# A change to a kernel

A Trainium2 kernel in raw Bass. Each change is traced through the code before it is run; then its result is given, and at the end why.

## The inputs

From the reference program:

~~~python
kernel_name = 'mk_gnn_preln_d2_gnn_r8_91cdb6'
~~~

The reference program's inputs, by name, type and shape:

~~~text
x: float32 [6250, 128]
src: int32 [206250]
dst: int32 [206250]
edge_attr_50: float32 [206250, 50]
edge_type_3: int32 [206250]
node_type_3: int32 [6250]
L0_gnn_emb_table: float32 [3, 128]
L0_gnn_W: float32 [3, 128, 128]
L0_gnn_att_src: float32 [3, 128]
L0_gnn_att_dst: float32 [3, 128]
L0_gnn_bias: float32 [3, 128]
L1_gnn_fW1: float32 [50, 128]
L1_gnn_fb1: float32 [128]
L1_gnn_fW2: float32 [128, 128]
L1_gnn_fb2: float32 [128]
L1_gnn_dW: float32 [128, 128]
L1_gnn_db: float32 [128]
L1_gnn_uW1: float32 [128, 128]
L1_gnn_ub1: float32 [128]
L1_gnn_uW2: float32 [128, 128]
L1_gnn_ub2: float32 [128]
~~~

## The kernel

This version passes the check below. Parts that the changes do not touch are left out, as marked.

~~~python
import numpy as np
import concourse.bass as bass
from concourse import mybir
from contextlib import ExitStack
N, D, NT, RBF = 6250, 128, 3, 50
E = 206250
P = 128
CH = 6
UE = CH * P
SL = 6
NU = -(-E // (UE * SL)) * SL
TURNS = NU // SL
# ... lines 13 to 17 left out
KEYS = NT * W
G = 7
TILES = -(-N // P)
GROUPS = TILES // G
GN = G * P
# ... lines 23 to 25 left out
ROW = D + 1 + NT
# ... lines 27 to 30 left out
PIECES = 3 * NT
HALVES = ((0, 4), (4, G))
assert TILES % G == 0 and TQ <= P and GN // 2 <= 512
fp32, bf16 = mybir.dt.float32, mybir.dt.bfloat16
i32, u16 = mybir.dt.int32, mybir.dt.uint16
ALU, ACT, AX = mybir.AluOpType, mybir.ActivationFunctionType, mybir.AxisListType
def gather(eng, out, table, idx, done):
    eng.indirect_dma_start(out=out, out_offset=None, in_=table[:, :],
                           in_offset=bass.IndirectOffsetOnAxis(ap=idx, axis=0)).then_inc(done, 16)
class Held:
    def __init__(self, nc, ctx):
        sb = lambda name, shape, dt=fp32: ctx.enter_context(nc.sbuf_tensor(name, shape, dt))
        self.cst = sb("cst", [P, 3 * P + KEYS + 4])
        c = self.cst
        self.ident = c[:, 0:P]
# ... lines 46 to 48 left out
        self.kind = c[:, 3 * P + KEYS:3 * P + KEYS + 1]
        self.third = c[:, 3 * P + KEYS + 1:]
        self.dst = sb("dst", [P, NU, CH], u16)
        self.key = sb("key", [P, NU, CH], bf16)
        self.ubase = sb("ubase", [P, NU])
        self.base = sb("base", [P, NU])
        self.base_i = sb("base_i", [P, NU], i32)
        self.wide = sb("wide", [P, 1])
        self.narrow = sb("narrow", [P, 1])
        self.passes = sb("passes", [P, 1], i32)
        self.sweep = sb("sweep", [P, 1])
        self.plan = sb("plan", [P, NU, CH])
        self.first_x = self.plan[:, :, :].rearrange("p u c -> p (u c)")[:, 0:GN].rearrange("p (t f) -> p t f", t=G)
def constants():
    c = np.zeros((P, 3 * P + KEYS + 4), np.float32)
    c[:, 0:P] = np.eye(P)
    c[:, P:2 * P] = 1
    c[32, 2 * P:3 * P] = -1
    c[:, 3 * P:3 * P + KEYS] = np.arange(KEYS)
    c[:, 3 * P + KEYS] = np.arange(P) % NT
    for k in range(3):
        c[k * NT:(k + 1) * NT, 3 * P + KEYS + 1 + k] = 1
    return c
def prepare(nc, h, a, acc, state, typ, table, project, sources):
    with ExitStack() as ctx:
        sb = lambda name, shape, dt=fp32: ctx.enter_context(nc.sbuf_tensor("pr_" + name, shape, dt))
        pb = lambda name, n=1024: ctx.enter_context(nc.psum_tensor("pr_" + name, [P, n], fp32))
        sem = lambda name: ctx.enter_context(nc.semaphore("pr_" + name))
        raw = h.plan[:, :, :].bitcast(i32)
        ends = acc[0:TQ, 2, 4 * GN:4 * GN + 3 * UE].bitcast(i32).rearrange("u (q e) -> u q e", q=3)
        low, high = sb("low", [TQ, 3]), sb("high", [TQ, 3])
# ... lines 80 to 92 stand in the diff
             "row target back as leaky").split())
        block = ctx.enter_context(nc.Block())
# ... lines 95 to 114 stand in the diff
            sp.dma_start(ends[:, :, :], a["dst_by_unit"].rearrange("(q u) e -> u q e", q=3)).then_inc(ends_in, 16)
            sp.dma_start(raw[:, :, :], a["dst"][:, :, :]).then_inc(dst_in, 16)
# ... lines 117 to 125 stand in the diff
                    sp.wait_ge(s_dst, 1)
                    sp.dma_start(raw[:, :, :], a["edge_type_3"][:, :, :]).then_inc(typ_in, 16)
                if g:
                    store(g - 1)
            store(GROUPS - 2)
            store(GROUPS - 1)
            sp.wait_ge(ones_in, 16)
            sp.wait_ge(s_filled, 2)
            sp.wait_ge(s_leaky, GROUPS)
            for first in (0, 32):
# ... lines 136 to 169 stand in the diff
        @block.tensor
        def _(pe):
            def embeddings(g):
                pe.wait_ge(s_onehot, g + 1)
                if g == 0:
                    pe.wait_ge(s_pieces, 7)
# ... lines 176 to 208 stand in the diff
                last = nc.tensor.matmul(ps_s[:, 2 * t:2 * t + 2], wt[:, t, :], att[:, 2 * t:2 * t + 2], start=True, stop=True)
            last.then_inc(s_weights, 1)
# ... lines 211 to 241 stand in the diff
                act.wait_ge(s_var, g + 1)
                nc.scalar.activation(dev[:, :], moments[:, :, 1], ACT.Sqrt, bias=eps[:, :]).then_inc(s_dev, 1)
                if g > 1:
                    sources_of(g - 2)
                act.wait_ge(s_shift, g + 1)
                if g > 2:
                    act.wait_ge(out_done[g % 3], 16 * (g // 3))
# ... lines 249 to 259 stand in the diff
        def _(dve):
# ... lines 261 to 275 stand in the diff
                    last = nc.vector.bn_stats(stats[:, t, :], x[:, g % 2, t, :])
                last.then_inc(s_stats, 1)
                dve.wait_ge(s_stats, g + 1)
                for t in range(G):
                    last = nc.vector.bn_aggr(moments[:, t, :], stats[:, t, :])
                last.then_inc(s_var, 1)
                dve.wait_ge(s_dev, g + 1)
                nc.vector.reciprocal(inv[:, :], dev[:, :]).then_inc(s_inv, 1)
                dve.wait_ge(s_inv, g + 1)
                nc.vector.scalar_tensor_tensor(out=shift[:, :], in0=moments[:, :, 0], scalar=-1.0, in1=inv[:, :],
                                               op0=ALU.mult, op1=ALU.mult).then_inc(s_shift, 1)
            def split_embeddings():
                dve.wait_ge(emb_in, 16)
                dve.wait_ge(cst_in, 16)
                nc.vector.tensor_copy(piece[0][:, :], emb[:, :]).then_inc(s_pieces, 1)
                dve.wait_ge(s_pieces, 1)
                nc.vector.tensor_tensor(rest[:, :], emb[:, :], piece[0][:, :], ALU.subtract).then_inc(s_pieces, 1)
                dve.wait_ge(s_pieces, 2)
                nc.vector.tensor_copy(piece[1][:, :], rest[:, :]).then_inc(s_pieces, 1)
                dve.wait_ge(s_pieces, 3)
                nc.vector.tensor_tensor(rest[:, :], rest[:, :], piece[1][:, :], ALU.subtract).then_inc(s_pieces, 1)
                dve.wait_ge(s_pieces, 4)
                nc.vector.tensor_scalar(piece[2][:, :], rest[:, :], h.third[0:PIECES, 2:3], None, ALU.mult).then_inc(s_pieces, 1)
                for k in range(2):
                    dve.wait_ge(s_pieces, 5 + k)
                    nc.vector.scalar_tensor_tensor(out=piece[2][:, :], in0=piece[k][:, :], scalar=h.third[0:PIECES, k:k + 1], in1=piece[2][:, :],
                                                   op0=ALU.mult, op1=ALU.add).then_inc(s_pieces, 1)
            def weights():
                dve.wait_ge(s_weights, 1)
                nc.vector.tensor_copy(rows_w[:, 0:2 * NT].rearrange("p (k t) -> p k t", k=2),
# ... lines 306 to 314 stand in the diff
                dve.wait_ge(s_ends, 3)
                nc.vector.tensor_reduce(out=widest[:, :], in_=wide[:, :], op=ALU.max, axis=AX.X).then_inc(s_ends, 1)
            def windows():
                dve.wait_ge(s_spread, 1)
                nc.vector.tensor_copy(h.ubase[:, :], ps_t[:, 0:NU])
                nc.vector.tensor_reduce(out=top[:, :], in_=ps_t[:, NU:NU + TQ], op=ALU.max, axis=AX.X).then_inc(s_steps, 1)
                dve.wait_ge(s_steps, 1)
                nc.vector.tensor_scalar(h.wide[:, :], top[:, :], W - 0.5, None, ALU.is_gt).then_inc(s_steps, 1)
                dve.wait_ge(s_steps, 2)
                nc.vector.tensor_scalar(h.narrow[:, :], h.wide[:, :], -1.0, 1.0, ALU.mult, ALU.add)
                nc.vector.tensor_scalar(h.passes[:, :], h.wide[:, :], PASSES - 1.0, 1.0, ALU.mult, ALU.add)
            def leaky(g):
                dve.wait_ge(s_target, 2 * g + 2)
                own = state[32:32 + NT, 0, g * GN:(g + 1) * GN]
                nc.vector.scalar_tensor_tensor(out=own, in0=own, scalar=SLOPE, in1=own, op0=ALU.mult, op1=ALU.max).then_inc(s_leaky, 1)
            nc.vector.memset(h.sweep[:, :], 0.0).then_inc(s_const, 1)
            nc.vector.memset(eps[:, :], EPS).then_inc(s_const, 1)
            nc.vector.memset(rows_w[:, :], 0.0)
            moments_of(0)
            split_embeddings()
            for g in range(1, GROUPS):
                normalised(g - 1)
                if g == 1:
                    weights()
# ... lines 339 to 352 stand in the diff
def start_pass(nc, dve, h, r, steps, key_ready, begun, rel, typ=None, less_key=None):
    done = [0]
    def link(ins):
        done[0] += 1
        ins.then_inc(steps, 1)
        dve.wait_ge(steps, r * STEPS + done[0])
    link(nc.vector.tensor_tensor(h.base[:, :], h.ubase[:, :], h.narrow[:, :].to_broadcast([P, NU]), ALU.mult))
    link(nc.vector.tensor_tensor(h.base[:, :], h.base[:, :], h.sweep[:, :].to_broadcast([P, NU]), ALU.add))
    nc.vector.tensor_copy(h.base_i[:, :], h.base[:, :])
    link(nc.vector.tensor_tensor(rel, h.dst[:, :, :], h.base[:, :].unsqueeze(2).to_broadcast([P, NU, CH]), ALU.subtract))
    link(nc.vector.scalar_tensor_tensor(out=h.sweep[:, :], in0=h.wide[:, :], scalar=float(W), in1=h.sweep[:, :], op0=ALU.mult, op1=ALU.add))
    link(nc.vector.tensor_scalar(h.key[:, :, :], rel, -0.5, None, ALU.is_gt))
    link(nc.vector.scalar_tensor_tensor(out=h.key[:, :, :], in0=rel, scalar=W - 0.5, in1=h.key[:, :, :], op0=ALU.is_lt, op1=ALU.mult))
    if typ is not None:
        link(nc.vector.scalar_tensor_tensor(out=rel, in0=typ[:, :, :], scalar=float(W), in1=rel, op0=ALU.mult, op1=ALU.add))
    link(nc.vector.scalar_tensor_tensor(out=rel, in0=rel, scalar=1.0, in1=h.key[:, :, :], op0=ALU.add, op1=ALU.mult))
    if typ is None:
# ... lines 370 to 372 left out
    if less_key is not None:
        nc.vector.tensor_scalar(less_key, rel, -1.0, -STEP, ALU.add, ALU.mult).then_inc(key_ready, 1)
    else:
        nc.vector.tensor_scalar(h.key[:, :, :], rel, -1.0, None, ALU.add).then_inc(key_ready, 1)
# ... lines 377 to 380 left out
def bases(nc, engine, h, first, count):
    return nc.values_load_multi_w_load_instructions(h.base_i[0:1, bass.ds(first, count)], engines=[engine],
                                                    min_val=0, max_val=N,
                                                    skip_runtime_bounds_check_because="a destination is a node, a padding edge's is N")[1]
# ... lines 385 to 419 left out
class Carry:
    def __init__(self, sb, sem, width, project):
# ... lines 422 to 424 left out
        self.rows_in, self.list_in, self.carried = sem("rows_in"), sem("list_in"), sem("carried")
# ... lines 426 to 431 left out
    def collect(self, nc, sp, table, b, q):
        todo = range(q * P // (SPAN * LOADS), (q + 1) * P // (SPAN * LOADS))
        for first in range(todo[0], todo[-1] + 1, 8):
            part = range(first, min(first + 8, todo[-1] + 1))
            rows = nc.values_load_multi_w_load_instructions(
                self.lists[:, b, part[0]:part[-1] + 1], engines=[mybir.EngineType.SP], min_val=0, max_val=N - 1,
                skip_runtime_bounds_check_because="a source is a node")[1]
            for p, row in zip(part, rows):
                sp.dma_start(self.stage[p:p + 1, b, :], table[bass.ds(row, 1), :]).then_inc(self.rows_in, 16)
def load_indices(nc, sp, a, h, idx, idx_in, gathered, landed, carry, table, xg, xg_free, ahead=lambda r, i, v: None):
# ... lines 442 to 454 left out
    def span(r, t, b, first=False):
        for q in range(SPAN * LOADS):
# ... lines 457 to 466 left out
            carry.collect(nc, sp, table, 1 - b, q)
# ... lines 468 to 489 left out
def gather_units(pool, h, table, xg, width, idx, idx_in, gathered, xg_free, pool_turn, carry):
    with pool.Fori(0, pass_count(pool, h)) as r:
        def turn(i, first, count, carried=None):
            for s in range(count):
# ... lines 494 to 497 left out
                taken = carried is not None and s == CARRY_SLOT
                for c in range(CH - 1 if taken else chunks_of(i, s)):
                    k = s % LOAD * CH + c
                    gather(pool, xg[:, s, c, 0:width], table, idx[s // LOAD][:, k:k + 1], gathered[s])
# ... lines 502 to 514 left out
def attention_edges(nc, h, a, acc, state, typ, table, project, sources):
    with ExitStack() as ctx:
        sb = lambda name, shape, dt=fp32: ctx.enter_context(nc.sbuf_tensor("ae_" + name, shape, dt))
        pb = lambda name, n=512: ctx.enter_context(nc.psum_tensor("ae_" + name, [P, n], fp32))
        sem = lambda name: ctx.enter_context(nc.semaphore("ae_" + name))
        idx, idx_in = sources.idx, sources.idx_in
        xg = sb("xg", [P, XS, CH, ROW])
        oh3, pick = sb("oh3", [P, CH, NT], bf16), sb("pick", [P, CH, NT])
# ... lines 523 to 533 left out
        ps_tz, ps_c, ps_k, ps_a = (pb("ps_" + k) for k in "tz c k a".split())
# ... lines 535 to 540 left out
        gathered = [sem(f"gathered{s}") for s in range(XS)]
        carry = Carry(sb, sem, ROW, project)
        landed, pool_turn, steps, key_ready, begun, rise_zero = (
            sem(k) for k in "landed pool_turn steps key_ready begun rise_zero".split())
        (s_oh, s_pick, s_score, s_dst, s_raw, s_masked, s_upper, s_leaky, s_high, s_turned, s_highk, s_z, s_new, s_rise,
         s_less, s_rescale, s_sub, s_e, s_sum, s_by_key, s_back, s_scaled, s_den) = (sem("s_" + k) for k in (
             "oh pick score dst raw masked upper leaky high turned highk z new rise less rescale sub e sum by_key back scaled den").split())
        merged = sem("merged")
        den_out = [sem(f"den_out{t}") for t in range(NT)]
        block = ctx.enter_context(nc.Block())
        def kv(ap):
            return ap.rearrange("p (t n) -> p t n", t=NT)
# ... lines 553 to 555 left out
        def _(sp):
            project.load(sp, a)
            load_indices(nc, sp, a, h, idx, idx_in, gathered, landed, carry, table, xg, s_sum)
# ... lines 559 to 561 left out
            for t in range(NT):
                sp.wait_ge(den_out[t], 16)
        @block.gpsimd
        def _(pool):
            gather_units(pool, h, table, xg, ROW, idx, idx_in, gathered, s_sum, pool_turn, carry)
        @block.scalar
        def _(act):
            with act.Fori(0, pass_count(act, h)) as r:
# ... lines 570 to 574 left out
                def copy_sums(n, fresh):
                    if not fresh:
                        act.wait_ge(s_back, n - 1)
                    act.wait_ge(s_sum, n + XS)
                    nc.scalar.copy(by_key[:, :], ps_k[0:KEYS, 0:D + 1]).then_inc(s_by_key, 1)
# ... lines 580 to 582 left out
                def raw(n, s, fresh):
# ... lines 584 to 586 left out
                    act.wait_ge(s_score, n)
# ... lines 588 to 625 left out
        def _(pe):
# ... lines 627 to 629 left out
            with pe.Fori(0, pass_count(pe, h)) as r:
# ... lines 631 to 639 left out
                def back(n, fresh):
                    pe.wait_ge(s_by_key, n)
                    if not fresh:
                        pe.wait_ge(s_den, n - 1)
                    nc.tensor.transpose(ps_a[:, 0:KEYS], by_key[:, 0:D], h.ident[0:KEYS, 0:KEYS])
                    nc.tensor.matmul(ps_a[64:65, KEYS:2 * KEYS], by_key[:, D:D + 1], h.ident[0:KEYS, 0:KEYS], start=True, stop=True).then_inc(s_back, 1)
                def turned(n):
                    pe.wait_ge(s_high, n)
                    nc.tensor.transpose(ps_tz[0:KEYS, 0:P], high[:, :], h.ident).then_inc(s_turned, 1)
                def targets(n, base, fresh):
                    if not fresh:
                        pe.wait_ge(s_raw, n - 1)
                    nc.tensor.matmul(kv(ps_c[:, 0:KEYS]), h.ones[0:1, :], state[0:1, :, bass.ds(base, W)], start=True, stop=True).then_inc(s_dst, 1)
                def highest_row(n):
                    pe.wait_ge(s_highk, n)
                    nc.tensor.matmul(ps_z[0:65, 0:KEYS], high_k[:, :].to_broadcast([KEYS, 65]), h.ident[0:KEYS, 0:KEYS],
# ... lines 656 to 660 left out
                def turn(i, first, count):
                    base = bases(nc, mybir.EngineType.PE, h, i * SL, count)
                    for s in range(count):
# ... lines 664 to 671 left out
                        targets(n, base[s], first and s == 0)
                        if lag3:
                            sums(n - 3, s - 3, range(CH // 2, CH), False)
                            back(n - 3, first and s == 3)
                        if lag1:
                            turned(n - 1)
# ... lines 678 to 685 left out
                turned(n)
                back(n - 2, False)
# ... lines 688 to 690 left out
                back(n - 1, False)
                sums(n, last, range(REST_CH), False, REST_CH)
                back(n, False)
            pe.wait_ge(project.loaded, 48)
            pe.wait_ge(merged, 1)
            project.first(nc, acc, 0, 0)
            project.pair(nc, acc, 0)
            project.pair(nc, acc, 1)
        @block.vector
        def _(dve):
            nc.vector.memset(rise[:, :, :], 0.0).then_inc(rise_zero, 1)
            with dve.Fori(0, pass_count(dve, h)) as r:
                def types(unit):
                    of = typ[:, bass.ds(unit, 1), :].rearrange("p o c -> p (o c)")
                    nc.vector.tensor_tensor(oh3[:, :, :], of.unsqueeze(2).to_broadcast([P, CH, NT]),
                                            h.iota[:, 0:NT].unsqueeze(1).to_broadcast([P, CH, NT]), ALU.is_equal).then_inc(s_oh, 1)
                def score(n, s, i, carried, j):
# ... lines 708 to 710 left out
                    nc.vector.tensor_tensor(pick[:, :, :], oh3[:, :, :], xg[:, s % XS, :, D + 1:ROW], ALU.mult).then_inc(s_pick, 1)
                    dve.wait_ge(s_pick, n)
                    nc.vector.tensor_reduce(out=sc[:, s % 2, :], in_=pick[:, :, :], op=ALU.add, axis=AX.X).then_inc(s_score, 1)
                def mask(n, s):
                    dve.wait_ge(s_raw, n)
                    nc.vector.scalar_tensor_tensor(out=scores, in0=off[:, s % 2, :, :].rearrange("p (h c) k -> p h (c k)", h=2), scalar=-1.0,
                                                   in1=scores, op0=ALU.mult, op1=ALU.add).then_inc(s_masked, 1)
                def leaky(n, s):
                    dve.wait_ge(s_upper, n)
                    nc.vector.scalar_tensor_tensor(out=by_half[s % 3], in0=scores, scalar=SLOPE, in1=upper[:, :].rearrange("p (h k) -> p h k", h=2),
                                                   op0=ALU.mult, op1=ALU.add).then_inc(s_leaky, 1)
# ... lines 722 to 736 left out
                def subtract(n, s):
                    dve.wait_ge(s_less, n)
                    nc.vector.tensor_tensor(by_chunk[s % 3], by_chunk[s % 3], less_max[s % 2].unsqueeze(1).to_broadcast([P, CH, KEYS]),
                                            ALU.add).then_inc(s_sub, 1)
                def scale(n, s, base, fresh, final):
# ... lines 742 to 745 left out
                    nc.vector.tensor_tensor(acc[:, :, win], acc[:, :, win], kv(rescale[s % 2]), ALU.mult)
# ... lines 747 to 749 left out
                def add_sums(n, base, final):
# ... lines 751 to 753 left out
                    dve.wait_ge(s_back, n)
                    nc.vector.tensor_tensor(acc[:, :, win], acc[:, :, win], kv(ps_a[:, 0:KEYS]), ALU.add)
                    nc.vector.tensor_tensor(state[64:65, :, win], state[64:65, :, win], kv(ps_a[64:65, KEYS:2 * KEYS]), ALU.add).then_inc(s_den, 1)
                def step(n, s, i, unit, base, stages, fresh, carried=None, j=0, late=0):
# ... lines 758 to 760 left out
                    if look:
                        types(unit)
# ... lines 763 to 777 left out
                def turn(i, first, count, carried, j=0):
                    back = 0 if first else 4
                    base = bases(nc, mybir.EngineType.DVE, h, i * SL - back, count - 2 + back)
                    for s in range(count):
                        step(r * UNITS + i * SL + s + 1, s, i, i * SL + s, lambda k: base[s + back - k],
# ... lines 783 to 792 left out
            for t in range(1, NT):
                nc.vector.tensor_tensor(project.bias[:, 0, :], project.bias[:, 0, :], project.bias[:, t, :], ALU.add).then_inc(project.summed, 1)
                dve.wait_ge(project.summed, t)
PAIRS = ((0, 1), (2, 3), (4, 5), (6,))
class Project:
    def __init__(self, nc, ctx):
        sb = lambda name, shape: ctx.enter_context(nc.sbuf_tensor("pj_" + name, shape, fp32))
        self.w, self.dw, self.bias = sb("w", [P, NT, D]), sb("dw", [P, D]), sb("bias", [P, NT, D])
        shared = sb("den", [P, NT, P])
        self.den = shared[0:TILES, :, :]
        self.carry_turn = ctx.enter_context(nc.semaphore("pj_carry_turn"))
        self.row_lists = shared[64:65, 0:2, :].bitcast(i32)
        self.loaded, self.summed, self.first_in, self.firsts, self.pairs, self.moved = (
            ctx.enter_context(nc.semaphore("pj_" + k)) for k in "loaded summed first_in firsts pairs moved".split())
    def load(self, sp, a):
        sp.dma_start(self.w[:, :, :], a["L0_gnn_W"].rearrange("t i o -> i t o")).then_inc(self.loaded, 16)
        sp.dma_start(self.dw[:, :], a["L1_gnn_dW"][:, :]).then_inc(self.loaded, 16)
        sp.dma_start(self.bias[:, :, :], a["L0_gnn_bias"].rearrange("(o t) f -> o t f", o=1).to_broadcast([P, NT, D])).then_inc(self.loaded, 16)
    def part(self, j, t):
        k = j % G
        if t == 0:
            at = k // 4 * 512 + k % 4 * P
        else:
            at = 1024 + self.pair_of(j) % 2 * 512 + k % 2 * 2 * P + (t - 1) * P
        return self.ring[:, at:at + P]
    def pair_of(self, j):
        return len(PAIRS) * (j // G) + j % G // 2
    def product(self, nc, acc, j, t):
        return nc.tensor.matmul(self.part(j, t), acc[:, t, j * P:(j + 1) * P], self.w[:, t, :], start=True, stop=True)
    def first(self, nc, acc, g, half):
        for k in range(*HALVES[half]):
            last = self.product(nc, acc, g * G + k, 0)
        last.then_inc(self.firsts, 1)
    def pair(self, nc, acc, n):
        g, q = divmod(n, len(PAIRS))
        for k in PAIRS[q]:
            for t in range(1, NT):
                last = self.product(nc, acc, g * G + k, t)
        last.then_inc(self.pairs, 1)
class Sources:
    def __init__(self, nc, ctx, phase):
        self.idx = [ctx.enter_context(nc.sbuf_tensor(f"{phase}_idx{v}", [P, LOAD * CH], i32)) for v in range(LOADS)]
        self.idx_in = [ctx.enter_context(nc.semaphore(f"{phase}_idx_in{v}")) for v in range(LOADS)]
RUNS = ((0, 1), (2, 3), (4, 5, 6))
def part_counts():
    order = [(k, 0) for k in range(G)]
    order += [(g * G + k, t) for g in range(GROUPS) for run in RUNS for t in range(1, NT) for k in run]
    return {part: n + 1 for n, part in enumerate(order)}
def finish_attention(nc, h, a, acc, table, y, project, sources):
    with ExitStack() as ctx:
        sb = lambda name, shape, dt=fp32: ctx.enter_context(nc.sbuf_tensor("fa_" + name, shape, dt))
        pb = lambda name: ctx.enter_context(nc.psum_tensor("fa_" + name, [P, 1024], fp32))
        sem = lambda name: ctx.enter_context(nc.semaphore("fa_" + name))
        r, db = sb("r", [P, NT, TILES]), sb("db", [P, D])
# ... lines 847 to 850 left out
        ht = sb("ht", [P, GN])
        ps_h, ps_m = pb("ps_h"), pb("ps_m")
        ps_den = ps_m[:, 0:NT * TILES].rearrange("p (t j) -> p t j", t=NT)
        x_in, stored = ([sem(f"{k}{s}") for s in range(n)] for k, n in (("x_in", GROUPS), ("stored", 2)))
        (s_den, s_inverted, db_in, epsilon, s_bias, s_xb, s_scaled, s_part, s_stats, s_var,
         s_dev, s_inv, s_shift, s_relu, s_late, s_y, s_turned, s_ht, s_hd, s_hdc) = (sem(k) for k in (
             "den inverted db_in eps bias xb scaled part stats var dev inv shift relu late y turned ht hd hdc").split())
        parts = part_counts()
        block = ctx.enter_context(nc.Block())
        def rows(g):
            return x[:, g - 1, :, :] if g else h.first_x
        @block.sync
        def _(sp):
            def load_x(g):
                sp.dma_start(rows(g), a["x"][g, :, :, :]).then_inc(x_in[g], 16)
            def store(g, a0=0, a1=G, late=0):
                sp.wait_ge(s_hdc, g + 1 + late)
                sp.dma_start(table[g * GN + a0 * P:g * GN + a1 * P, :].rearrange("(t p) r -> p t r", p=P), hd[:, g % 2, a0:a1, :]).then_inc(stored[g % 2], 16)
            for g in range(1, 4):
                load_x(g)
            sp.dma_start(db[:, :], a["L1_gnn_db"].rearrange("(o f) -> o f", o=1).to_broadcast([P, D])).then_inc(db_in, 16)
# ... lines 872 to 876 left out
            for n, k in enumerate((1, 0)):
                store(GROUPS - 1, *HALVES[k], n)
# ... lines 879 to 881 left out
        def _(pool):
            def add_bias(g):
                if g:
                    pool.wait_ge(x_in[g], 16)
                else:
                    pool.wait_ge(project.first_in, 16)
                for a0, a1 in HALVES:
                    nc.gpsimd.tensor_tensor(rows(g)[:, a0:a1, :], rows(g)[:, a0:a1, :],
                                            project.bias[:, 0, :].unsqueeze(1).to_broadcast([P, a1 - a0, D]),
                                            ALU.add).then_inc(s_bias if g else s_xb, 1)
            def add_scaled(g):
                for k, (a0, a1) in enumerate(HALVES):
                    pool.wait_ge(s_bias, 2 * g - 1 + k)
                    pool.wait_ge(s_scaled, 2 * g - 1 + k)
                    nc.gpsimd.tensor_tensor(rows(g)[:, a0:a1, :], rows(g)[:, a0:a1, :], scaled[:, g % 2, a0:a1, :], ALU.add).then_inc(s_xb, 1)
            def add_relu(g):
                pool.wait_ge(s_relu, 2 * g + 2)
                nc.gpsimd.tensor_tensor(y[:, g, :, :], rows(g), relu[:, g % 2, :, :], ALU.add).then_inc(s_y, 1)
            pool.wait_ge(project.summed, NT - 1)
# ... lines 901 to 911 left out
        def _(pe):
            def first(g, k):
                if g == 1:
                    pe.wait_ge(s_part, max(parts[j, 0] for j in range(*HALVES[k])))
                else:
                    pe.wait_ge(s_scaled, 2 * (g - 1) - 1 + k)
                project.first(nc, acc, g, k)
            def pair(n):
                g, q = divmod(n - 2, len(PAIRS))
                pe.wait_ge(s_part, max(parts[g * G + k, NT - 1] for k in PAIRS[q]))
                project.pair(nc, acc, n)
            def turn(g, k):
                a0, a1 = HALVES[k]
# ... lines 925 to 930 left out
                for j in range(a0, a1):
                    last = nc.tensor.transpose(ps_h[:, j * P:(j + 1) * P], relu[:, g % 2, j, :], h.ident)
                last.then_inc(s_turned, 1)
            def messages(g, halves=(0, 1)):
                for n, k in enumerate(halves):
# ... lines 936 to 940 left out
                    for j in range(*HALVES[k]):
                        last = nc.tensor.matmul(ps_m[:, j * P:(j + 1) * P], ht[:, j * P:(j + 1) * P], project.dw[:, :], start=True, stop=True)
                    last.then_inc(s_hd, 1)
            for t in range(NT):
                last = nc.tensor.transpose(ps_den[:, t, :], project.den[:, t, :], h.ident[0:TILES, 0:TILES])
            last.then_inc(s_den, 1)
            project.first(nc, acc, 0, 1)
# ... lines 948 to 970 left out
        def _(act):
            def scale_first(g, k):
# ... lines 973 to 976 left out
                for j in range(*HALVES[k]):
                    last = nc.scalar.activation(scaled[:, g % 2, j, :], project.part(g * G + j, 0), ACT.Identity, scale=r[:, 0, g * G + j:g * G + j + 1])
# ... lines 979 to 982 left out
            for g in range(GROUPS):
# ... lines 984 to 993 left out
                for a0, a1 in HALVES[:2 if g < GROUPS - 1 else 1]:
                    for j in range(a0, a1):
                        last = nc.scalar.activation(relu[:, g % 2, j, :], rows(g)[:, j, :], ACT.Relu, bias=shift[:, j:j + 1], scale=inv[:, j:j + 1])
                    last.then_inc(s_relu, 1)
                for n, k in enumerate(order):
                    a0, a1 = HALVES[k]
# ... lines 1000 to 1002 left out
                    nc.scalar.copy(ht[:, a0 * P:a1 * P], ps_h[:, a0 * P:a1 * P]).then_inc(s_ht, 1)
        @block.vector
        def _(dve):
            def combine(g, run, kinds=range(1, NT)):
                for t in kinds:
                    for k in run:
                        j = g * G + k
                        half = 1 if k < HALVES[0][1] else 2
# ... lines 1011 to 1018 left out
                        nc.vector.scalar_tensor_tensor(out=rows(g)[:, k, :], in0=project.part(j, t), scalar=r[:, t, j:j + 1], in1=rows(g)[:, k, :],
                                                       op0=ALU.mult, op1=ALU.add).then_inc(s_part, 1)
            def store_messages(g):
# ... lines 1022 to 1024 left out
                nc.vector.tensor_tensor(hd[:, g % 2, :, :], ps_m[:, 0:GN].rearrange("p (t f) -> p t f", t=G),
                                        db[:, :].unsqueeze(1).to_broadcast([P, G, D]), ALU.add).then_inc(s_hdc, 1)
            def late_rows(g):
                a0, a1 = HALVES[1]
# ... lines 1029 to 1034 left out
                nc.vector.tensor_scalar(relu[:, g % 2, a0:a1, :], relu[:, g % 2, a0:a1, :], 0.0, None, ALU.max).then_inc(s_late, 1)
            def late_messages(g):
                dve.wait_ge(stored[g % 2], 16 * (g // 2))
                for n, k in enumerate((1, 0)):
                    a0, a1 = HALVES[k]
                    dve.wait_ge(s_hd, 2 * g + n + 1)
                    nc.vector.tensor_tensor(hd[:, g % 2, a0:a1, :], ps_m[:, a0 * P:a1 * P].rearrange("p (t f) -> p t f", t=a1 - a0),
                                            db[:, :].unsqueeze(1).to_broadcast([P, a1 - a0, D]), ALU.add).then_inc(s_hdc, 1)
            def group(g):
                for run in RUNS:
                    for k in run:
                        dve.wait_ge(s_part, parts[g * G + k, NT - 1])
# ... lines 1047 to 1084 left out
def convolution_edges(nc, h, a, acc, update, table, sources, project):
    with ExitStack() as ctx:
        sb = lambda name, shape, dt=fp32: ctx.enter_context(nc.sbuf_tensor("ce_" + name, shape, dt))
        pb = lambda name, n=1024: ctx.enter_context(nc.psum_tensor("ce_" + name, [P, n], fp32))
        sem = lambda name: ctx.enter_context(nc.semaphore("ce_" + name))
# ... lines 1090 to 1100 left out
        sem_landed = sem("landed")
        gathered = [sem(f"gathered{s}") for s in range(XS)]
        ea_in = [sem(f"ea_in{v}") for v in range(LOADS)]
        carry = Carry(sb, lambda name: sem("c_" + name), D, project)
        (w_in, pool_turn, steps, key_ready, begun, cleared, s_hid, s_act, s_flt, s_bias, s_msg, s_sum, s_acc) = (
            sem("c_" + k) for k in "w_in pool_turn steps key_ready begun cleared hid act flt bias msg sum acc".split())
        block = ctx.enter_context(nc.Block())
        @block.sync
        def _(sp):
            sp.dma_start(fw1[:, :], a["L1_gnn_fW1"][:, :]).then_inc(w_in, 16)
            sp.dma_start(fb1[:, :], a["L1_gnn_fb1"].rearrange("(f o) -> f o", o=1)).then_inc(w_in, 16)
            sp.dma_start(fw2[:, :], a["L1_gnn_fW2"][:, :]).then_inc(w_in, 16)
            sp.dma_start(fb2[:, :], a["L1_gnn_fb2"].rearrange("(o f) -> o f", o=1).to_broadcast([P, D])).then_inc(w_in, 16)
# ... lines 1114 to 1118 left out
            load_indices(nc, sp, a, h, sources.idx, sources.idx_in, gathered, sem_landed, carry, table, xg, s_msg, attributes)
        @block.scalar
        def _(act):
            act.wait_ge(w_in, 64)
# ... lines 1123 to 1136 left out
        def _(pe):
            pe.sem_inc(s_hid, XS)
            pe.wait_ge(w_in, 64)
            with pe.Fori(0, pass_count(pe, h)) as r:
# ... lines 1141 to 1148 left out
                def sums(n, s, fresh, count=CH):
                    if not fresh:
                        pe.wait_ge(s_acc, n - 2)
# ... lines 1152 to 1177 left out
        def _(dve):
            dve.sem_inc(s_msg, XS)
            nc.vector.memset(h.sweep[:, :], 0.0).then_inc(cleared, 1)
            nc.vector.memset(acc[:, :], 0.0).then_inc(cleared, 1)
            dve.wait_ge(cleared, 2)
            dve.wait_ge(w_in, 64)
            with dve.Fori(0, pass_count(dve, h)) as r:
                def one_hot(unit, s):
                    keys = h.key[:, bass.ds(unit, 1), :].rearrange("p o c -> p (o c)")
                    nc.vector.tensor_tensor(hot[:, s % 3, :, :], h.iota[:, 0:W].unsqueeze(1).to_broadcast([P, CH, W]),
                                            keys.unsqueeze(2).to_broadcast([P, CH, W]), ALU.is_equal)
                def messages(n, s, i, carried, j=0):
                    filt = ps_f[s % 2][:, 0:CH * D].rearrange("p (c f) -> p c f", c=CH)
                    dve.wait_ge(s_flt, n)
                    nc.vector.tensor_tensor(filt, filt, fb2[:, :].unsqueeze(1).to_broadcast([P, CH, D]), ALU.add).then_inc(s_bias, 1)
# ... lines 1193 to 1196 left out
                def merge(n, s, base, fresh):
                    dve.wait_ge(s_sum, n)
                    if not fresh:
                        dve.wait_ge(s_acc, n - 1)
                    win = bass.ds(base, W)
                    nc.vector.tensor_tensor(acc[:, win], acc[:, win], ps_a[s % 2][:, 0:W], ALU.add).then_inc(s_acc, 1)
                def turn(i, first, count, carried, j=0):
                    back = 0 if first else 4
# ... lines 1205 to 1221 left out
                dve.wait_ge(s_acc, n)
class Update:
    def __init__(self, nc, ctx):
        sb = lambda name, shape: ctx.enter_context(nc.sbuf_tensor("up_" + name, shape, fp32))
        self.w1, self.b1, self.w2, self.b2 = sb("w1", [D, D]), sb("b1", [D, 1]), sb("w2", [D, D]), sb("b2", [P, D])
        self.loaded = ctx.enter_context(nc.semaphore("up_loaded"))
    def load(self, sp, a):
# ... lines 1229 to 1231 left out
        sp.dma_start(self.b2[:, :], a["L1_gnn_ub2"].rearrange("(o f) -> o f", o=1).to_broadcast([P, D])).then_inc(self.loaded, 16)
def finish(nc, h, acc, update, y, out):
    with ExitStack() as ctx:
        sb = lambda name, shape, dt=fp32: ctx.enter_context(nc.sbuf_tensor("fi_" + name, shape, dt))
        pb = lambda name: ctx.enter_context(nc.psum_tensor("fi_" + name, [P, 1024], fp32))
        sem = lambda name: ctx.enter_context(nc.semaphore("fi_" + name))
        hid = sb("hid", [P, 2, GN])
        ps_u, ps_y = [pb(f"ps_u{s}") for s in range(2)], [pb(f"ps_y{s}") for s in range(2)]
        (out_done, s_u, s_hid, s_v, s_bias, s_y) = (sem(k) for k in "out_done u hid v bias y".split())
# ... lines 1241 to 1243 left out
        def _(sp):
            with sp.Fori(0, GROUPS) as g:
                sp.wait_ge(s_y, g + 1)
                sp.dma_start(out[bass.ds(g * GN, GN), :].rearrange("(t p) f -> p t f", p=P),
                             y[:, bass.ds(g, 1), :, :].rearrange("p o t f -> p (o t) f")).then_inc(out_done, 16)
            sp.wait_ge(out_done, 16 * GROUPS)
# ... lines 1250 to 1289 left out
        def _(dve):
            dve.wait_ge(update.loaded, 64)
            def add_bias(g):
                of = y[:, bass.ds(g, 1), :, :].rearrange("p o t f -> p (o t) f")
                nc.vector.tensor_tensor(of, of, update.b2[:, :].unsqueeze(1).to_broadcast([P, G, D]), ALU.add).then_inc(s_bias, 1)
            def add_update(g, s):
# ... lines 1296 to 1298 left out
                nc.vector.tensor_tensor(of, of, ps_y[s][:, 0:GN], ALU.add).then_inc(s_y, 1)
# ... lines 1300 to 1305 left out
def program(nc, a, out):
    table0 = nc.dram_tensor("table0", (NP, ROW), fp32).ap()
    table1 = nc.dram_tensor("table1", (NP, D), fp32).ap()
    with ExitStack() as ctx:
# ... lines 1310 to 1312 left out
        with ExitStack() as banks:
            with nc.sbuf_tensor("state", [P, NT, NW], fp32) as state, nc.sbuf_tensor("typ", [P, NU, CH], bf16) as typ:
# ... lines 1315 to 1319 left out
        update = Update(nc, ctx)
# ... lines 1321 to 1356 left out
~~~

## The check

Each version is built for the chip and then run in the instruction-level simulator with its race detector on. The run must end, and the outputs must be finite and agree with the reference within bounds. A version can fail by a data race, a semaphore race, a deadlock, NaN or inf, wrong values, a read of memory that it has not written, or a refusal by the build. The simulator fills memory that was never written with NaN and refuses most reads of bytes that still belong to an earlier tile.

## Change 1, to the kernel above

~~~diff
--- before.py
+++ after.py
@@ -80,13 +80,14 @@
         wide, widest, top = sb("wide", [TQ, 3]), sb("widest", [TQ, 1]), sb("top", [P, 1])
         wt, att, rows_w = project.w, sb("att", [P, 2 * NT]), sb("rows_w", [P, 64])
         emb, rest, piece = sb("emb", [PIECES, D]), sb("rest", [PIECES, D]), [sb(f"piece{k}", [PIECES, D], bf16) for k in range(3)]
-        nt_i, nt1h = sb("nt_i", [PIECES, GN], i32), sb("nt1h", [PIECES, GN], bf16)
+        nt_i = sb("nt_i", [PIECES, 2, GN], i32)
+        nt1h = sb("nt1h", [PIECES, GN], bf16), h.key[0:PIECES, :, :].rearrange("p u c -> p (u c)")[:, 0:GN]
         x, rows, xt = sb("x", [P, 2, G, D]), sb("rows", [P, 3, G, ROW]), sb("xt", [P, GN])
         stats, moments = sb("stats", [P, G, 6]), sb("moments", [P, G, 2])
         dev, inv, shift, eps, early = sb("dev", [P, G]), sb("inv", [P, G]), sb("shift", [P, G]), sb("eps", [P, 1]), sb("early", [P, 1])
         ps_e, ps_x, ps_s, ps_l, ps_t = pb("ps_e"), pb("ps_x"), pb("ps_s", 512), pb("ps_l", 1024), pb("ps_t", 512)
-        (cst_in, ends_in, dst_in, typ_in, w_in, emb_in, nt_in, ones_in) = (sem(k) for k in "cst_in ends_in dst_in typ_in w_in emb_in nt_in ones_in".split())
-        x_in, out_done = [sem(f"x_in{s}") for s in range(2)], [sem(f"out_done{s}") for s in range(3)]
+        (cst_in, ends_in, dst_in, typ_in, w_in, emb_in, ones_in) = (sem(k) for k in "cst_in ends_in dst_in typ_in w_in emb_in ones_in".split())
+        x_in, nt_in, out_done = ([sem(f"{k}{s}") for s in range(n)] for k, n in (("x_in", 2), ("nt_in", 2), ("out_done", 3)))
         (s_dst, s_typ, s_ends, s_spread, s_steps, s_weights, s_score, s_const, s_filled, s_pieces, s_onehot, s_emb, s_stats, s_var, s_dev,
          s_inv, s_shift, s_relu, s_feat, s_turn, s_xt, s_acc, s_third, s_row, s_target, s_back, s_as, s_leaky) = (sem(k) for k in (
              "dst typ ends spread steps weights score const filled pieces onehot emb stats var dev inv shift relu feat turn xt acc third "
@@ -95,20 +96,25 @@
         def part(k):
             a0, a1 = HALVES[k]
             return a0 * P, a1 * P
+        def pieces(g):
+            return enumerate(HALVES if g == GROUPS - 1 else ((0, G),), g + 1)
         @block.sync
         def _(sp):
             def types(g):
-                sp.dma_start(nt_i[:, :], a["node_type_3"][0:1, g * GN:(g + 1) * GN].to_broadcast([PIECES, GN])).then_inc(nt_in, 16)
+                sp.dma_start(nt_i[:, g % 2, :], a["node_type_3"][0:1, g * GN:(g + 1) * GN].to_broadcast([PIECES, GN])).then_inc(nt_in[g % 2], 16)
             def load_x(g):
                 sp.dma_start(x[:, g % 2, :, :], a["x"][g, :, :, :]).then_inc(x_in[g % 2], 16)
             def store(g):
-                sp.wait_ge(s_feat, g + 1)
-                sp.wait_ge(s_as, g + 1)
-                sp.dma_start(table[g * GN:(g + 1) * GN, :].rearrange("(t p) r -> p t r", p=P), rows[:, g % 3, :, :]).then_inc(out_done[g % 3], 16)
+                for n, (a0, a1) in pieces(g):
+                    sp.wait_ge(s_feat, n)
+                    sp.wait_ge(s_as, n)
+                    sp.dma_start(table[g * GN + a0 * P:g * GN + a1 * P, :].rearrange("(t p) r -> p t r", p=P),
+                                 rows[:, g % 3, a0:a1, :]).then_inc(out_done[g % 3], 16)
             load_x(0)
             sp.dma_start(emb[:, :], a["emb"][:, :]).then_inc(emb_in, 16)
             sp.dma_start(h.cst[:, :], a["cst"][:, :]).then_inc(cst_in, 16)
             types(0)
+            types(1)
             load_x(1)
             sp.dma_start(wt[:, :, :], a["w_t"][:, :, :]).then_inc(w_in, 16)
             sp.dma_start(att[:, :], a["att"][:, :]).then_inc(w_in, 16)
@@ -117,9 +123,9 @@
             sp.dma_start(state[64:65, :, :].rearrange("o t n -> o (t n)").rearrange("o (k c) -> o k c", k=16), a["ones"][:, :]).then_inc(ones_in, 16)
             first_indices(sp, a, sources.idx, sources.idx_in)
             for g in range(GROUPS - 1):
-                sp.wait_ge(s_onehot, g + 1)
-                types(g + 1)
                 if g + 2 < GROUPS:
+                    sp.wait_ge(s_onehot, g + 1)
+                    types(g + 2)
                     sp.wait_ge(s_relu, g + 1)
                     load_x(g + 2)
                 if g == 0:
@@ -136,34 +142,36 @@
                 sp.dma_start(state[first:first + 1, 1:NT, 0:NP].rearrange("o t (k c) -> o t k c", k=8),
                              state[first + 1:first + NT, 0, 0:NP].rearrange("t (k c) -> t k c", k=8)).then_inc(project.moved, 16)
             for s in range(3):
-                sp.wait_ge(out_done[s], 16 * len(range(s, GROUPS, 3)))
+                sp.wait_ge(out_done[s], 16 * len(range(s, GROUPS + 3 * (s == (GROUPS - 1) % 3), 3)))
         @block.gpsimd
         def _(pool):
             def one_hot(g):
-                pool.wait_ge(nt_in, 16 * g + 16)
-                if g:
-                    pool.wait_ge(s_emb, g)
-                else:
+                pool.wait_ge(nt_in[g % 2], 16 * (g // 2) + 16)
+                if g > 1:
+                    pool.wait_ge(s_emb, g - 1)
+                elif g == 0:
                     pool.wait_ge(cst_in, 16)
-                nc.gpsimd.tensor_scalar(nt1h[:, :], nt_i[:, :], h.kind[0:PIECES, :], None, ALU.is_equal).then_inc(s_onehot, 1)
+                nc.gpsimd.tensor_scalar(nt1h[g % 2][:, :], nt_i[:, g % 2, :], h.kind[0:PIECES, :], None, ALU.is_equal).then_inc(s_onehot, 1)
             def third_copy(g):
-                pool.wait_ge(s_xt, g + 1)
                 if g == 4:
                     pool.wait_ge(s_ends, 2)
-                nc.gpsimd.tensor_copy(acc[:, 2, g * GN:(g + 1) * GN], xt[:, :]).then_inc(s_third, 1)
+                for n, (a0, a1) in pieces(g):
+                    pool.wait_ge(s_xt, n)
+                    last = nc.gpsimd.tensor_copy(acc[:, 2, g * GN + a0 * P:g * GN + a1 * P], xt[:, a0 * P:a1 * P])
+                last.then_inc(s_third, 1)
             nc.gpsimd.memset(rows[:, :, :, D:D + 1], 1.0)
             for k, pad in enumerate((state[0:64, :, NP:NW], acc[:, :, NP:NW])):
                 if k:
                     pool.wait_ge(s_filled, k)
                 nc.gpsimd.memset(pad, 0.0).then_inc(s_filled, 1)
-            one_hot(0)
-            one_hot(1)
+            for g in range(3):
+                one_hot(g)
             pool.wait_ge(dst_in, 16)
             nc.gpsimd.tensor_copy(h.dst[:, :, :], raw[:, :, :]).then_inc(s_dst, 1)
             for g in range(GROUPS):
                 third_copy(g)
-                if g + 2 < GROUPS:
-                    one_hot(g + 2)
+                if g + 3 < GROUPS:
+                    one_hot(g + 3)
                 if g == 0:
                     pool.wait_ge(typ_in, 16)
                     nc.gpsimd.tensor_copy(typ[:, :, :], raw[:, :, :]).then_inc(s_typ, 1)
@@ -176,33 +184,34 @@
                 else:
                     pe.wait_ge(s_feat, g)
                 for t in range(G):
-                    last = nc.tensor.matmul(ps_e[:, t * P:(t + 1) * P], nt1h[:, t * P:(t + 1) * P], piece[2][:, :], start=True, stop=True)
+                    last = nc.tensor.matmul(ps_e[:, t * P:(t + 1) * P], nt1h[g % 2][:, t * P:(t + 1) * P], piece[2][:, :], start=True, stop=True)
                 last.then_inc(s_emb, 1)
             def turn(g):
-                pe.wait_ge(s_feat, g + 1)
+                for n, (a0, a1) in pieces(g):
+                    pe.wait_ge(s_feat, n)
+                    if g:
+                        pe.wait_ge(s_xt, g)
+                    for t in range(a0, a1):
+                        last = nc.tensor.transpose(ps_x[:, t * P:(t + 1) * P], rows[:, g % 3, t, 0:D], h.ident)
+                    last.then_inc(s_turn, 1)
+            def score_rows(g, k):
+                n0, n1 = part(k)
+                pe.wait_ge(s_xt, g + 1 + (k if g == GROUPS - 1 else 0))
                 if g:
-                    pe.wait_ge(s_xt, g)
-                for t in range(G):
-                    last = nc.tensor.transpose(ps_x[:, t * P:(t + 1) * P], rows[:, g % 3, t, 0:D], h.ident)
-                last.then_inc(s_turn, 1)
-            def score_rows(g):
-                if g == 0:
-                    pe.wait_ge(s_score, 2)
-                pe.wait_ge(s_xt, g + 1)
-                for k in range(2):
-                    n0, n1 = part(k)
-                    if g:
-                        pe.wait_ge(s_target, 2 * g - 1 + k)
-                    nc.tensor.matmul(ps_l[0:64, n0:n1], rows_w[:, :], xt[:, n0:n1], start=True, stop=True).then_inc(s_row, 1)
+                    pe.wait_ge(s_target, 2 * g - 1 + k)
+                nc.tensor.matmul(ps_l[0:64, n0:n1], rows_w[:, :], xt[:, n0:n1], start=True, stop=True).then_inc(s_row, 1)
             def back(g):
                 if g:
                     pe.wait_ge(s_as, g)
                 for k in range(2):
                     pe.wait_ge(s_target, 2 * g + k + 1)
+                    if k and g == GROUPS - 1:
+                        pe.wait_ge(s_as, g + 1)
                     for t in range(*HALVES[k]):
                         last = nc.tensor.transpose(ps_s[:, 8 * t:8 * t + 2 * NT], state[0:2 * NT, 0, g * GN + t * P:g * GN + (t + 1) * P],
                                                    h.ident[0:2 * NT, 0:2 * NT])
-                last.then_inc(s_back, 1)
+                    if k or g == GROUPS - 1:
+                        last.then_inc(s_back, 1)
             embeddings(0)
             pe.wait_ge(w_in, 32)
             for t in range(NT):
@@ -211,31 +220,39 @@
             pe.wait_ge(cst_in, 16)
             for g in range(GROUPS):
                 turn(g)
+                if g == GROUPS - 1:
+                    score_rows(g, 0)
+                if g:
+                    back(g - 1)
                 if g + 1 < GROUPS:
                     embeddings(g + 1)
-                if g:
-                    back(g - 1)
-                if g == 2:
+                if g == 3:
                     pe.wait_ge(s_ends, 4)
                     for q in range(3):
                         nc.tensor.matmul(ps_t[:, q * TQ:(q + 1) * TQ], low[:, q:q + 1].to_broadcast([TQ, P]), h.ident[0:TQ, 0:TQ], start=True, stop=True)
                     nc.tensor.matmul(ps_t[:, 3 * TQ:4 * TQ], widest[:, :].to_broadcast([TQ, P]), h.ident[0:TQ, 0:TQ],
                                      start=True, stop=True).then_inc(s_spread, 1)
-                score_rows(g)
+                if g == 0:
+                    pe.wait_ge(s_score, 2)
+                if g < GROUPS - 1:
+                    score_rows(g, 0)
+                score_rows(g, 1)
             back(GROUPS - 1)
         @block.scalar
         def _(act):
             def copies(g):
-                act.wait_ge(s_xt, g + 1)
+                act.wait_ge(s_xt, g + 1 + (g == GROUPS - 1))
                 nc.scalar.copy(acc[:, 0:2, g * GN:(g + 1) * GN], xt[:, :].unsqueeze(1).to_broadcast([P, 2, GN])).then_inc(s_acc, 1)
-            def targets(g):
-                for k in range(2):
+            def targets(g, only=None):
+                for k in range(2) if only is None else (only,):
                     n0, n1 = part(k)
                     act.wait_ge(s_row, 2 * g + k + 1)
                     nc.scalar.copy(state[0:64, 0, g * GN + n0:g * GN + n1], ps_l[0:64, n0:n1]).then_inc(s_target, 1)
             def sources_of(g):
-                act.wait_ge(s_back, g + 1)
-                nc.scalar.copy(rows[:, g % 3, :, D + 1:ROW], ps_s[:, 0:8 * G].rearrange("p (t k) -> p t k", k=8)[:, :, NT:2 * NT]).then_inc(s_as, 1)
+                for n, (a0, a1) in pieces(g):
+                    act.wait_ge(s_back, n)
+                    nc.scalar.copy(rows[:, g % 3, a0:a1, D + 1:ROW],
+                                   ps_s[:, 8 * a0:8 * a1].rearrange("p (t k) -> p t k", k=8)[:, :, NT:2 * NT]).then_inc(s_as, 1)
             act.wait_ge(s_const, 2)
             nc.scalar.activation(early[:, :], eps[:, :], ACT.Sqrt)
             for g in range(GROUPS):
@@ -249,11 +266,14 @@
                 for t in range(G):
                     last = nc.scalar.activation(rows[:, g % 3, t, 0:D], x[:, g % 2, t, :], ACT.Relu, bias=shift[:, t:t + 1], scale=inv[:, t:t + 1])
                 last.then_inc(s_relu, 1)
-                if g:
+                if 0 < g < GROUPS - 1:
+                    targets(g - 1)
                     copies(g - 1)
-                    targets(g - 1)
+            copies(GROUPS - 2)
+            targets(GROUPS - 2)
+            targets(GROUPS - 1, 0)
             sources_of(GROUPS - 2)
-            targets(GROUPS - 1)
+            targets(GROUPS - 1, 1)
             sources_of(GROUPS - 1)
             copies(GROUPS - 1)
         @block.vector
@@ -261,15 +281,17 @@
             def normalised(g):
                 dve.wait_ge(s_relu, g + 1)
                 dve.wait_ge(s_emb, g + 1)
-                own = rows[:, g % 3, :, 0:D]
-                nc.vector.tensor_tensor(own, own, ps_e[:, 0:GN].rearrange("p (t f) -> p t f", t=G), ALU.add).then_inc(s_feat, 1)
+                for n, (a0, a1) in pieces(g):
+                    own = rows[:, g % 3, a0:a1, 0:D]
+                    nc.vector.tensor_tensor(own, own, ps_e[:, a0 * P:a1 * P].rearrange("p (t f) -> p t f", t=a1 - a0), ALU.add).then_inc(s_feat, 1)
             def turned(g):
-                dve.wait_ge(s_turn, g + 1)
-                if g:
-                    dve.wait_ge(s_acc, g)
-                    dve.wait_ge(s_third, g)
-                    dve.wait_ge(s_row, 2 * g)
-                nc.vector.tensor_copy(xt[:, :], ps_x[:, 0:GN]).then_inc(s_xt, 1)
+                for n, (a0, a1) in pieces(g):
+                    dve.wait_ge(s_turn, n)
+                    if g:
+                        dve.wait_ge(s_acc, g)
+                        dve.wait_ge(s_third, g)
+                        dve.wait_ge(s_row, 2 * g)
+                    nc.vector.tensor_copy(xt[:, a0 * P:a1 * P], ps_x[:, a0 * P:a1 * P]).then_inc(s_xt, 1)
             def moments_of(g):
                 dve.wait_ge(x_in[g % 2], 16 * (g // 2) + 16)
                 for t in range(G):
@@ -306,9 +328,10 @@
                                       ps_s[:, 0:2 * NT].rearrange("p (t k) -> p k t", k=2)).then_inc(s_score, 1)
                 dve.wait_ge(s_score, 1)
                 nc.vector.tensor_tensor(rows_w[:, 32:32 + NT], rows_w[:, 0:NT], rows_w[:, NT:2 * NT], ALU.add).then_inc(s_score, 1)
-            def limits():
+            def lower_limits():
                 dve.wait_ge(ends_in, 16)
                 nc.vector.tensor_reduce(out=low[:, :], in_=ends[:, :, :], op=ALU.min, axis=AX.X).then_inc(s_ends, 1)
+            def upper_limits():
                 nc.vector.tensor_reduce(out=high[:, :], in_=ends[:, :, :], op=ALU.max, axis=AX.X).then_inc(s_ends, 1)
                 dve.wait_ge(s_ends, 2)
                 nc.vector.tensor_tensor(wide[:, :], high[:, :], low[:, :], ALU.subtract).then_inc(s_ends, 1)
@@ -339,14 +362,16 @@
                 moments_of(g)
                 turned(g - 1)
                 if g == 1:
-                    limits()
-                if g == 4:
+                    lower_limits()
+                if g == 2:
+                    upper_limits()
+                if g == 5:
                     windows()
                 if g > 2:
                     leaky(g - 3)
             normalised(GROUPS - 1)
+            turned(GROUPS - 1)
             leaky(GROUPS - 3)
-            turned(GROUPS - 1)
             leaky(GROUPS - 2)
             leaky(GROUPS - 1)
 STEPS = 8
~~~

### Trace

**Step 1. Hunks in diff order.**
- Allocation: `nt_i` grows to `[9, 2, 896]` i32. `nt1h` becomes a pair, the second member a view of `h.key`. `nt_in` becomes two semaphores.
- `pieces(g)` is added. SP: `types` alternates slots, `store` goes by pieces, `types(1)` comes early and `types(g + 2)` sits in the loop. The last `out_done` count changes.
- Pool: `one_hot` runs three ahead, `third_copy` by pieces.
- PE: `turn` by pieces, `score_rows(g, k)`, `back` with an extra `s_as` wait and two `s_back` increments in the last group, a new order, and the spread at g = 3.
- ACT: `targets(g, only)`, `sources_of` by pieces, a new order and tail.
- DVE: `normalised` and `turned` by pieces, `limits` split between g = 1 and g = 2, `windows` at g = 5, `turned(6)` earlier.

**Step 2. Python and operands.** TILES = 49, GROUPS = 7, GN = 896. `HALVES` is (0,4),(4,7). `nt1h = sb(...), h.key[...]` makes a tuple. The view has 270·6 = 1620 bf16 elements, and 896 fit. `[:, t * P:(t + 1) * P]` is legal on both members, each on partitions 0 to 8, as is `piece[2]`. The three-way unpack gives lists of 2, 2 and 3. `pieces(g)` yields n = g+1 for g < 6, and n = 7, 8 for g = 6.

**Step 3. Who else uses `h.key` here?** The printed uses are in `start_pass` and the one-hot of `convolution_edges`, outside `prepare`. Nothing in `prepare` but `one_hot` and `embeddings` touches it, and `embeddings` reads only after `s_onehot`. The overlay is clean.

**Step 4. Space.** Growth is 3584 bytes. W and NW stand in unseen lines, so the total is an estimate with W = 32, NW = 6304: acc and state 151296, typ 3240, Held about 18152, Project 5120, indices about 288. `prepare`: `nt_i` 7168, `nt1h` 1792, x 7168, rows 11088, xt 3584, the rest about 2432, together 33232. The sum is about 211328. The Trainium skill's page "SBUF — State Buffer" gives about 208 KiB usable, 212992 bytes. About 1.5 KB remains for padding. It fits on this estimate, not with certainty.

**Step 5. `nt_i` slots.** `types(0)` and `types(1)` go first. In loop g, `wait_ge(s_onehot, g + 1)` precedes `types(g + 2)`, so `one_hot(g)` has read that slot. Waits: g = 2 needs `nt_in[0]` 32, g = 5 needs `nt_in[1]` 48, g = 6 needs `nt_in[0]` 64. Loads 0, 2, 4, 6 give 64 and 1, 3, 5 give 48. Can two loads on one semaphore fill each other's count? `types(2)` is issued after `one_hot(0)`, which had seen the full 16, so no.

**Step 6. `nt1h` slots.** `one_hot(g)` for g > 1 waits `s_emb >= g - 1`, which is `embeddings(g - 2)`, the last reader of slot g%2. For g = 1 the slot is fresh, and `cst_in` was awaited on the same queue at g = 0.

**Step 7. Can the start lock up?** Pool stops in `one_hot(2)` for `s_emb` 1 and `types(2)`. `embeddings(0)` needs `s_onehot` 1 and `s_pieces` 7, neither of which needs later Pool work. SP issues `types(2)` after `s_onehot` 1 and only afterwards waits `s_dst`. Pool then increments `s_dst`, and SP loads the types before Pool waits `typ_in`. No cycle.

**Step 8. Middle trip, g = 3.** DVE does `normalised(2)` (relu 3, emb 3), `moments_of(3)`, `turned(2)`. ACT after its Sqrt waits `s_back` 2 in `sources_of(1)`. `back(1)` sits in PE loop 2 after `turn(2)`, needing `s_feat` 3, `s_as` 1 and `s_target` 4, which ACT gave in loop 2. PE then runs `embeddings(3)`, needing `s_onehot` 4 from Pool loop 0. That `one_hot(3)` needs `s_emb` 2 and `types(3)` from SP loop 1. SP's `store(0)` follows `types(3)`. `targets(2)` gets `s_row` 5 and 6 from PE loop 2, after `turned(2)` raises `s_xt` to 3. The trip closes.

**Step 9. Limits.** `low` raises `s_ends` to 1 and `high` to 2, and `third_copy(4)` waits 2 before writing acc columns 3584 and up, over `ends`. Neither an earlier third copy nor the pad at 6272 overlaps it. PE waits 4 in loop 3, and DVE gives 3 and 4 in loop 2. `windows()` in DVE loop 5 follows `turned(4)`, whose `turn(4)` comes after the spread on PE. Order holds.

**Step 10. `ps_s` and weights.** `back(0)` is the first overwrite after `weights()` reads `ps_s`. It sits in PE loop 1, and `pe.wait_ge(s_score, 2)` still stands in loop 0. It also protects the first read of `rows_w`.

**Step 11. Last group, features and xt.** `normalised(6)` gives `s_feat` 7, 8. `turn(6)` writes `ps_x` columns 0 to 511, bank 0, then 512 to 895, bank 1. DVE reads bank 0 after `s_turn` 7 while PE may write bank 1. Do they collide? The page "PSUM — Partial Sum Buffer" says accesses to different banks run clean, and the cut is exactly at 512 fp32. Overwriting xt waits `s_acc` 6, `s_third` 6, `s_row` 12, so every reader of group 5 is done. `copies(6)` waits `s_xt` 8, and `third_copy(6)` waits 7 and 8.

**Step 12. Last group, scores.** `score_rows(6, 0)` waits `s_xt` 7 and `s_target` 11, giving `s_row` 13. ACT runs copies(5), targets(5), `targets(6, 0)` (13), then `sources_of(5)`. `back(5)` follows `score_rows(6, 0)` on PE and needs `s_target` 12 and `s_as` 5, so `s_back` 6 arrives. Then `score_rows(6, 1)` needs `s_xt` 8 and `s_target` 12, and `targets(6, 1)` gets 14. No cycle.

**Step 13. Is `ps_s` hit while ACT reads it?** It is one bank. `back(6)` raises `s_back` to 7 after half 0, ACT reads it, and PE waits `s_as` 7 before the half-1 transposes. That wait closes the bank conflict. ACT reaches it, because `sources_of(6)` does its first piece before waiting `s_back` 8.

**Step 14. Stores.** Slot 0 gets groups 0, 3 and two pieces of 6: 64. The final wait is 16·len(range(0, 10, 3)) = 64; slots 1 and 2 wait 32. ACT's wait of 32 at g = 6 cannot be met by pieces of group 6, since those need `s_as` 7, after that wait. Each piece reads only tiles already covered by `s_feat` and `s_as`.

**Step 15. `leaky`.** It touches partitions 32 to 34 after `s_target` 2g+2; `back` reads partitions 0 to 5. The later move on SP waits `s_leaky` 7. `turned(6)` before `leaky(4)` needs nothing that `leaky` signals.

**Step 16. Weighing.** No fault follows from the printed lines. The riskiest new access is the second half of `back(6)` into the bank ACT is reading, closed by `pe.wait_ge(s_as, g + 1)`. The residual risk is the tight SBUF sum with unseen constants. The forecast is a pass.

Verdict before the run: it passes the check (chance of passing: 88 in 100).

### Result

The version passed the check. It also gave the right result on a Trainium2 chip.

## Why change 1 passed

A near version failed with a data race:

~~~text
PsumBankConflict: PSUM bank conflict (core 0): PE WRITE(pr_ps_s) and the earlier Activation READ(pr_ps_s) both use PSUM bank 4, partitions 0-31, and nothing orders them: the earlier instruction is Activation instruction #84 and engine PE is only synchronized with Activation instructions through #83.
Prior Instruction I-546 : ACT TensorCopy wait:S[pr_back]>=7 out=[dt.float32@pr_rows_set+129:[[2772, 128], [132, 4], [1, 3]]] in=[dt.float32@pr_ps_s_set+3:[[512, 128], [8, 4], [1, 3]]]  update:S[pr_as]++1
[cut]
~~~

From that version to this one:

~~~diff
--- before.py
+++ after.py
@@ -206,4 +206,6 @@
                 for k in range(2):
                     pe.wait_ge(s_target, 2 * g + k + 1)
+                    if k and g == GROUPS - 1:
+                        pe.wait_ge(s_as, g + 1)
                     for t in range(*HALVES[k]):
                         last = nc.tensor.transpose(ps_s[:, 8 * t:8 * t + 2 * NT], state[0:2 * NT, 0, g * GN + t * P:g * GN + (t + 1) * P],
~~~

The place most easily broken is the last group's `back`. All of `ps_s` is 512 fp32, one PSUM bank, and the change makes PE raise `s_back` after the first half as well. `sources_of` then reads tiles 0 to 3 of that bank while PE goes on to the transposes of tiles 4 to 6. The columns differ, but the bank and the quadrants are the same.

The line that holds it is `pe.wait_ge(s_as, g + 1)` under `if k and g == GROUPS - 1:`. With g = 6 it waits for 7, the increment on ACT's first-piece copy. ACT needs only `s_back` 7 for that copy, so no cycle arises.

The near version lacks exactly these two lines. Its message names PE WRITE(pr_ps_s) against the ACT copy I-546, which waits pr_back >= 7, reads four tiles of three columns and increments pr_as, in bank 4, with PE synchronized only through ACT instruction #83. The other half's `s_target` wait does not cover that copy, since `targets(GROUPS - 1, 1)` is issued before it yet does not order its completion.

The rule comes from the message and from the Trainium skill's page "PSUM — Partial Sum Buffer": two engines must not be in the same bank and quadrant at once, even at different addresses.

The trace in hindsight. The forecast was right. Step 13 decided it: it named the one-bank `ps_s`, the `s_back` count of 7 after half 0 and the `s_as` wait of 7, which is the pair in the near version's message. Recounted: the stores of slot 0 give 64, the `nt_in` waits 64 and 48, `s_row` and `s_target` end at 14. Step 4 rested on guessed W = 32 and NW = 6304 and left the space sum open; the build settles that the kernel fits. Step 3 rested partly on left-out lines for uses of `h.key`; the pass supports it. The correct chip result agrees with the bank order of steps 11 and 13.

To carry over. When a change splits one completion signal of a PSUM bank into two, so that another engine reads the first part early, check that the writer waits for that read before it writes the second part of the same bank, even at disjoint columns.
